# A change to a kernel

A Trainium2 kernel in raw Bass. Each change is traced through the code before it is run; then its result is given, and at the end why.

## The inputs

From the reference program:

~~~python
kernel_name = 'mk_vit_tower_d1_tok_img1024_r4_b8f14a'
~~~

The reference program's inputs, by name, type and shape:

~~~text
x: float32 [64, 3, 64, 64]
L0_tok_W: float32 [256, 768]
L0_tok_b: float32 [256]
L0_tok_pos_emb: float32 [16, 256]
L0_attn_W_DQ: float32 [128, 16]
L0_attn_W_UQ: float32 [16, 128]
L0_attn_W_DKV: float32 [256, 16]
L0_attn_W_UKV: float32 [32, 256]
L0_attn_W_QR: float32 [64, 16]
L0_attn_W_KR: float32 [64, 16]
L0_attn_W_O: float32 [16, 16]
L0_attn_q_norm_w: float32 [16]
L0_attn_k_norm_w: float32 [16]
L0_ffn_W1: float32 [4, 256, 1024]
L0_ffn_b1: float32 [4, 1024]
L0_ffn_W2: float32 [4, 1024, 256]
L0_ffn_b2: float32 [4, 256]
L0_ffn_Wu: float32 [256, 1]
L0_ffn_bu: float32 [1]
~~~

## The kernel

This version passes the check below. Parts that the changes do not touch are left out, as marked.

~~~python
from contextlib import ExitStack
import numpy as np
import concourse.bass as bass
from concourse import mybir
F32 = mybir.dt.float32
F32R = mybir.dt.float32r
BF16 = mybir.dt.bfloat16
FP16 = mybir.dt.float16
ALU = mybir.AluOpType
ACT = mybir.ActivationFunctionType
AXX = mybir.AxisListType.X
P = 128
D = 256
NC_ = D // P
H, HD = 16, 16
HC = P // HD
T = 16
IMGS = 64
TOK = IMGS * T
GROUPS = TOK // P
GI = P // T
HALF_GROUPS = GROUPS // 2
HT = TOK // 2
KF = 768 // P
E = 4
FF = 1024
FC = FF // P
CLS = 4
LN_EPS = 1e-5
RMS_EPS = 1.1920929e-07
SCALE = HD ** -0.5
MASKED = -1e30
LN3 = float(np.log(3.0))
PARTS = [(0, 0), (0, 1), (0, 2), (1, 0), (1, 1)]
THRESH = [None, -LN3, 0.0, LN3]
XR = 2
UNITS = [(0, 0), (1, 0), (0, 1), (1, 1), (2, 0), (2, 1), (3, 0), (3, 1)]
STAGES = 8
def attention_order():
    first, second = [], []
    start = {0: 0, 1: 0, 2: 1, 3: 1}
    for slot in range(STAGES + 1):
        first += [(slot - at, g) for g, at in start.items() if 0 <= slot - at < STAGES]
    start = {5: 2, 4: 0, 7: 8, 6: 6}
    for slot in range(2 * STAGES):
        second.append([(slot - at, g) for g, at in start.items() if 0 <= slot - at < STAGES])
    return first, second
FIRST, SECOND = attention_order()
ORDER = [("att", s, g) for s, g in FIRST]
_ffn = [(kind, n, fc) for n in range(len(UNITS)) for kind in ("layer1", "layer2") for fc in range(FC)]
for _slot, _items in enumerate(SECOND):
    _f = _ffn[2 * _slot:2 * _slot + 2]
    _a = [("att", s, g) for s, g in _items]
    ORDER += _a[:1] + _f[:1] + _a[1:2] + _f[1:] + _a[2:]
ORDER += _ffn[2 * len(SECOND):]
SPLIT = {8 + i: (i // 4, i % 4) for i in range(16)}
for _m, _n, _fc in ((4, 2, 0), (5, 3, 0), (6, 3, 4), (7, 4, 0)):
    for _q in range(4):
        SPLIT[ORDER.index(("layer2", _n, _fc + _q))] = (_m, _q)
SETUP = {}
_at = 0
for _n, _w in (("wdq", 128), ("wuq", 128), ("wdkv", 256), ("wuk", 256), ("wkr", 128), ("wqr", 128),
               ("wuv", 256), ("wo", 128), ("wk", 256), ("bias", 256)):
    SETUP[_n] = (_at, _at + _w)
    _at += _w
SETUP_W = _at
KEEP = {}
_at = 0
for _n, _w in (("pos", 256), ("wq", 256), ("wu", 256), ("b1", 32), ("bu", 1), ("ident", 128),
               ("block", HC), ("causal", T), ("eps", 1), ("power", 1)):
    KEEP[_n] = (_at, _at + _w)
    _at += _w
KEEP_W = _at
def build(nc, x, wtok, setup, keep, w1, w2, b2, out, h2s, ws):
    with ExitStack() as ctx:
        def sb(name, shape, dt=F32):
            return ctx.enter_context(nc.sbuf_tensor(name, shape, dt))
        def sem(name):
            return ctx.enter_context(nc.semaphore(name))
# ... lines 80 to 85 left out
        w1h = [sb(f"w1h{i}", [P, NC_, FF], F32R) for i in range(2)]
        w1l = [sb(f"w1l{i}", [P, NC_, FF], F32R) for i in range(2)]
        w2h = [sb(f"w2h{i}", [P, FC, D], F32R) for i in range(2)]
        w2l = [sb(f"w2l{i}", [P, FC, D], F32R) for i in range(2)]
        hid_h = sb("hid_h", [P, FC, HT], F32R)
        hid_l = sb("hid_l", [P, FC, HT], F32R)
        hid = sb("hid", [P, 2, HT])
        x2t_h = sb("x2t_h", [P, NC_, 2, HT], F32R)
        x2t_l = sb("x2t_l", [P, NC_, 2, HT], F32R)
# ... lines 95 to 102 left out
        sp16 = sb("sp16", [P, 4, 2, 2, P], FP16)
        kt3 = sb("kt3", [P, 4, 3, 2, P], BF16)
        v3 = sb("v3", [P, 4, 3, H, HD + 1], BF16)
        bd = sb("bd", [P, 2, 4, HC, P], FP16)
# ... lines 107 to 109 left out
        ssq = sb("ssq", [P, 4, 2 * H])
        rinv = sb("rinv", [P, 4, 2 * H])
# ... lines 112 to 117 left out
        wmix = sb("wmix", [P, GROUPS, 4])
        def kp(name):
            a, b = KEEP[name]
            return keep_sb[:, a:b]
        def st(name, rows=P):
            a, b = SETUP[name]
            return raw[0:rows, a:b]
        psum = ctx.enter_context(nc.psum_tensor("psum", [P, 8, 512], F32))
        bank = [psum[:, i, :] for i in range(8)]
        def pair(g):
            return (4, 6, 0, 2)[g] if g < HALF_GROUPS else 2 * (g % 2)
        def early(g):
            return bank[g] if g < HALF_GROUPS else bank[pair(g) + 1]
        def after(g):
            return bank[pair(g)]
        def proj_banks(g):
            return psum[:, pair(g):pair(g) + 2, :]
        ld_keep, ld_setup, ld_wtok, ld_b2 = sem("ld_keep"), sem("ld_setup"), sem("ld_wtok"), sem("ld_b2")
# ... lines 136 to 138 left out
        st_h2 = [sem(f"st_h2{i}") for i in range(4)]
        st_w = sem("st_w")
        st_out = sem("st_out")
        setup_pe, setup_u, setup_done, ones_ready = sem("setup_pe"), sem("setup_u"), sem("setup_done"), sem("ones_ready")
        patch_done, hnt_done, proj_done, qkt_done = sem("patch_done"), sem("hnt_done"), sem("proj_done"), sem("qkt_done")
        score_done, pt_done, ctx_done, x2t_done = sem("score_done"), sem("pt_done"), sem("ctx_done"), sem("x2t_done")
        stats_ready, std_ready, hn_ready, hnt_ready = sem("stats_ready"), sem("std_ready"), sem("hn_ready"), sem("hnt_ready")
        sq_ready, va_ready, vrest_ready, v_ready = sem("sq_ready"), sem("va_ready"), sem("vrest_ready"), sem("v_ready")
        ssq_ready, rms_ready, qk_ready = sem("ssq_ready"), sem("rms_ready"), sem("qk_ready")
        qka_ready, krest_ready, k_ready = sem("qka_ready"), sem("krest_ready"), sem("k_ready")
        qbd_ready, pbd_ready = sem("qbd_ready"), sem("pbd_ready")
        s_ready, p_ready, pta_ready = sem("s_ready"), sem("p_ready"), sem("pta_ready")
        stats2_ready, std2_ready, x2_ready = sem("stats2_ready"), sem("std2_ready"), sem("x2_ready")
        x2th_ready, x2tl_ready = sem("x2th_ready"), sem("x2tl_ready")
        z_ready, ez_ready, wmix_ready = sem("z_ready"), sem("ez_ready"), sem("wmix_ready")
        wh_ready, wl_ready = sem("wh_ready"), sem("wl_ready")
        l1_done, hid_ready, hidl_ready = sem("l1_done"), sem("hid_ready"), sem("hidl_ready")
        l2_done, acc_ready = sem("l2_done"), sem("acc_ready")
        bias_ready = sem("bias_ready")
        dve_chain, pool_chain = sem("dve_chain"), sem("pool_chain")
        def wslots(m):
            s = (m // 2) % 2
            hi, lo = ((w2h, w2l) if m % 2 else (w1h, w1l))
            return (hi[s][:, :, :].rearrange("p a b -> p (a b)"), lo[s][:, :, :].rearrange("p a b -> p (a b)"))
        def wait_slot_free(eng, m):
            e = m // 2
            if e >= 2:
                n = UNITS.index((e - 2, 1))
                if m % 2 == 0:
                    eng.wait_ge(l1_done, FC * (n + 1))
                else:
                    eng.wait_ge(l2_done, 2 * (n + 1))
        bd_uses = [(s, g) for _, s, g in [i for i in ORDER if i[0] == "att"] if s in (3, 5)]
        def bd_slot(s, g):
            return bd_uses.index((s, g)) % 2
        def wait_bd_free(eng, s, g):
            k = bd_uses.index((s, g)) - 2
            if k >= 0:
                s0, g0 = bd_uses[k]
                eng.wait_ge(score_done if s0 == 3 else ctx_done, g0 + 1)
        block = ctx.enter_context(nc.Block())
        @block.sync
        def _(sp):
            def load_x(g):
                if g >= XR:
                    sp.wait_ge(patch_done, g - XR + 1)
                sp.dma_start(xt[:, g % XR, :, :], x[g]).then_inc(ld_x[g % XR], 16)
            def load_raw(m):
                e = m // 2
                for q in range(4):
                    if m == 0:
                        if q == 0:
                            sp.wait_ge(setup_done, 1)
                    else:
                        sp.wait_ge(wl_ready, 4 * (m - 1) + q + 1)
                    dst = raw[:, q * 512:(q + 1) * 512]
                    if m % 2 == 0:
                        c, f = q // 2, (q % 2) * 512
                        sp.dma_start(dst, w1[e][c * P:(c + 1) * P, f:f + 512]).then_inc(ld_raw[q], 16)
                    else:
                        sp.dma_start(dst.rearrange("p (c f) -> p c f", c=2),
                                     w2[e][2 * q * P:2 * (q + 1) * P, :].rearrange("(c p) f -> p c f", p=P)
                                     ).then_inc(ld_raw[q], 16)
            def load_acc(hf):
                for gg in range(4):
                    sp.wait_ge(st_h2[gg], 16 * (hf + 1))
                sp.wait_ge(st_w, 16 * (hf + 1))
                rows = h2s[hf * HT:(hf + 1) * HT, :].rearrange("(b j i) d -> j b i d", j=CLS, i=4)
                wrows = ws[hf * HT:(hf + 1) * HT, :].rearrange("(b j i) d -> j b i d", j=CLS, i=4)
                for j in range(CLS):
                    sp.dma_start(acc[:, hf * CLS + j, :], rows[j]).then_inc(ld_acc[hf], 16)
                    sp.dma_start(wcls[:, hf * CLS + j, :], wrows[j]).then_inc(ld_acc[hf], 16)
            sp.dma_start(keep_sb[:, :], keep).then_inc(ld_keep, 16)
            sp.dma_start(raw[:, 0:SETUP_W], setup).then_inc(ld_setup, 16)
            load_x(0)
# ... lines 214 to 217 left out
            load_x(3)
            load_raw(1)
            sp.dma_start(b2_sb[:, :, :].rearrange("p e d -> p (e d)"), b2).then_inc(ld_b2, 16)
            load_x(4)
            load_raw(2)
            load_x(5)
            load_raw(3)
            load_x(6)
            load_acc(0)
            load_x(7)
            load_acc(1)
            for m in range(4, 2 * E):
                load_raw(m)
            orow = out.rearrange("b (i j) d -> j b i d", j=CLS)
            for hf in range(2):
                n = UNITS.index((E - 1, hf))
                for j in range(CLS):
                    sp.wait_ge(acc_ready, 2 * n + j // 2 + 1)
                    sp.dma_start(orow[j, hf * 32:(hf + 1) * 32], acc[:, hf * CLS + j, :]).then_inc(st_out, 16)
            sp.wait_ge(st_out, 16 * 2 * CLS)
        @block.tensor
        def _(pe):
            ident = kp("ident")
            def mm(o, a, b, first, last, group=True):
                return pe.matmul(o, a, b, start=first, stop=last, skip_group_check=not group)
            def setup_products():
                pe.wait_ge(ld_keep, 16)
                pe.wait_ge(ld_setup, 16)
                for c in range(2):
                    r = mm(bank[5][:, c * P:(c + 1) * P], st("wuv", HD)[:, c * P:(c + 1) * P], st("wo", HD), True, True)
                r.then_inc(setup_pe, 1)
                mm(bank[4][:, 0:P], st("wdq"), st("wuq"), True, True)
                for c in range(2):
                    mm(bank[4][:, P:2 * P], st("wdkv")[:, c * P:(c + 1) * P], st("wuk")[:, c * P:(c + 1) * P], c == 0, c == 1)
                mm(bank[4][:, 2 * P:3 * P], st("wkr", 64), st("wqr", 64), True, True)
                pe.wait_ge(setup_u, 1)
                for c in range(2):
                    r = mm(bank[4][:, 3 * P:4 * P], st("wdkv")[:, c * P:(c + 1) * P], u_sb[:, c, :], c == 0, c == 1)
                r.then_inc(setup_pe, 1)
            def step(s, g):
# ... lines 258 to 273 left out
                elif s == 2:
# ... lines 275 to 282 left out
                    r.then_inc(proj_done, 1)
                elif s == 3:
                    pe.wait_ge(qk_ready, g + 1)
                    pe.wait_ge(vrest_ready, g + 1)
                    for c in range(NC_):
                        pe.transpose(after(g)[:, c * P:(c + 1) * P], normed[:, gg, c * P:(c + 1) * P], ident)
                    for c in range(NC_):
                        r = pe.transpose(after(g)[:, (2 + c) * P:(3 + c) * P], kbuf[:, gg, c * P:(c + 1) * P], ident)
                    r.then_inc(qkt_done, 1)
                elif s == 4:
                    pe.wait_ge(qbd_ready, g + 1)
                    pe.wait_ge(k_ready, g + 1)
                    for c in range(NC_):
                        for b in range(GI):
                            o = (c * GI + b) * T
                            for n, (a, m) in enumerate(PARTS):
                                r = mm(after(g)[:, o:o + T], bd[:, bd_slot(3, g), 2 * a + c, b, :],
                                       kt3[:, gg, m, c, b * T:(b + 1) * T], n == 0, n == len(PARTS) - 1)
                    r.then_inc(score_done, 1)
                elif s == 5:
                    pe.wait_ge(p_ready, g + 1)
                    for c in range(NC_):
                        r = pe.transpose(after(g)[:, c * P:(c + 1) * P], kbuf[:, gg, c * P:(c + 1) * P], ident)
                    r.then_inc(pt_done, 1)
                elif s == 6:
                    pe.wait_ge(pbd_ready, g + 1)
                    pe.wait_ge(v_ready, g + 1)
                    for h in range(H):
                        c, hc = h // HC, h % HC
                        for n, (a, m) in enumerate(PARTS):
                            r = mm(after(g)[:, h * (HD + 1):(h + 1) * (HD + 1)], bd[:, bd_slot(5, g), 2 * a + c, hc, :],
                                   v3[:, gg, m, h, :], n == 0, n == len(PARTS) - 1)
                    r.then_inc(ctx_done, 1)
                else:
                    pe.wait_ge(x2_ready, g + 1)
                    for c in range(NC_):
                        r = pe.transpose(after(g)[:, c * P:(c + 1) * P], normed[:, gg, c * P:(c + 1) * P], ident)
                    r.then_inc(x2t_done, 1)
            def layer1(n, fc):
                e, hf = UNITS[n]
                k = n * FC + fc
                if fc == 0:
                    pe.wait_ge(wl_ready, 4 * (2 * e + 1))
                    pe.wait_ge(x2tl_ready, 4 * (hf + 1))
                if k >= 2:
                    pe.wait_ge(hid_ready, k - 1)
                f = slice(fc * P, (fc + 1) * P)
                ps = bank[4 + k % 2]
                for c in range(NC_):
                    mm(ps[:, :], w1h[e % 2][:, c, f], x2t_h[:, c, hf, :], c == 0, False)
                    mm(ps[:, :], w1h[e % 2][:, c, f], x2t_l[:, c, hf, :], False, False)
                    r = mm(ps[:, :], w1l[e % 2][:, c, f], x2t_h[:, c, hf, :], False, c == NC_ - 1)
                r.then_inc(l1_done, 1)
            def layer2(n, fc):
                e, hf = UNITS[n]
                if fc == 0:
                    pe.wait_ge(wl_ready, 4 * (2 * e + 2))
                    if n:
                        pe.wait_ge(acc_ready, 2 * n)
                pe.wait_ge(hidl_ready, n * FC + fc + 1)
                for j in range(CLS):
                    t = slice(j * P, (j + 1) * P)
                    o = bank[6 + j // 2][:, (j % 2) * D:(j % 2 + 1) * D]
                    mm(o, hid_h[:, fc, t], w2h[e % 2][:, fc, :], fc == 0 and j % 2 == 0, False, False)
                    mm(o, hid_h[:, fc, t], w2l[e % 2][:, fc, :], False, False, False)
                    r = mm(o, hid_l[:, fc, t], w2h[e % 2][:, fc, :], False, fc == FC - 1, False)
                    if fc == FC - 1 and j % 2:
                        r.then_inc(l2_done, 1)
            setup_products()
            for kind, a, b in ORDER:
                {"att": step, "layer1": layer1, "layer2": layer2}[kind](a, b)
        @block.scalar
        def _(act):
            def two(ap):
                return ap.rearrange("p (a b) -> p a b", a=2)
            def step(s, g):
                gg = g % 4
                if s == 1:
                    act.wait_ge(hnt_done, g + 1)
                    act.activation(tbuf[:, gg, :, :], two(early(g)[:, 0:D]), ACT.Copy).then_inc(hnt_ready, 1)
                elif s == 2:
                    act.wait_ge(proj_done, g + 1)
                    ps = proj_banks(g)
                    act.activation(nk[:, gg, :, :].rearrange("p a (c f) -> p c a f", c=NC_),
                                   ps[:, :, 0:2 * P].rearrange("p c (a f) -> p c a f", a=2),
                                   ACT.Square).then_inc(sq_ready, 1)
                    if g == 0:
                        act.wait_ge(ones_ready, 1)
                    act.activation(v3[:, gg, 0, :, 0:HD].rearrange("p (c h) d -> p c h d", c=NC_),
                                   ps[:, :, 3 * P:4 * P].rearrange("p c (h d) -> p c h d", h=HC),
                                   ACT.Copy).then_inc(va_ready, 1)
                    act.wait_ge(ssq_ready, g + 1)
                    if g == 0:
                        act.wait_ge(ld_keep, 16)
                    act.activation(rinv[:, gg, :], ssq[:, gg, :], ACT.Sqrt, bias=kp("eps")).then_inc(rms_ready, 1)
                elif s == 3:
                    act.wait_ge(qkt_done, g + 1)
                    act.activation(sp16[:, gg, 0, :, :], two(after(g)[:, 0:D]), ACT.Copy)
                    act.activation(kt3[:, gg, 0, :, :], two(after(g)[:, D:2 * D]), ACT.Copy).then_inc(qka_ready, 1)
                elif s == 4:
                    act.wait_ge(s_ready, g + 1)
                    act.activation(kbuf[:, gg, :], kbuf[:, gg, :], ACT.Exp).then_inc(p_ready, 1)
                elif s == 5:
                    act.wait_ge(pt_done, g + 1)
                    act.activation(sp16[:, gg, 0, :, :], two(after(g)[:, 0:D]), ACT.Copy).then_inc(pta_ready, 1)
                elif s == 6:
                    act.wait_ge(stats2_ready, g + 1)
                    act.dma_start(h2s[g * P:(g + 1) * P, :], hres[:, gg, :]).then_inc(st_h2[gg], 16)
                elif s == 7:
                    act.wait_ge(x2t_done, g + 1)
                    for c in range(NC_):
                        r = act.activation(
                            x2t_h[:, c, g // 4, :].rearrange("p (j g b i) -> p g b j i", j=CLS, g=4, i=4)[:, gg],
                            after(g)[:, c * P:(c + 1) * P].rearrange("p (b j i) -> p b j i", j=CLS, i=4), ACT.Copy)
                    r.then_inc(x2th_ready, 1)
            def routing(hf):
                gs = slice(4 * hf, 4 * hf + 4)
                act.wait_ge(z_ready, hf + 1)
                act.activation(ez[:, gs], zt[:, gs], ACT.Exp, scale=-1.0).then_inc(ez_ready, 1)
                act.wait_ge(wmix_ready, hf + 1)
                act.dma_start(ws[hf * HT:(hf + 1) * HT, :].rearrange("(g p) i -> p g i", p=P),
                              wmix[:, gs, :]).then_inc(st_w, 16)
            def split_hi(m, quarter):
                act.wait_ge(ld_raw[quarter], 16 * (m + 1))
                wait_slot_free(act, m)
                f = slice(quarter * 512, (quarter + 1) * 512)
                act.activation(wslots(m)[0][:, f], raw[:, f], ACT.Copy).then_inc(wh_ready, 1)
            def hidden(n, fc):
                e, _ = UNITS[n]
                k = n * FC + fc
                act.wait_ge(l1_done, k + 1)
                if k >= 2:
                    act.wait_ge(hidl_ready, k - 1)
                b1 = kp("b1")[:, e * FC + fc:e * FC + fc + 1]
                act.activation(hid_h[:, fc, :], bank[4 + k % 2][:, :], ACT.Relu, bias=b1)
                act.activation(hid[:, k % 2, :], bank[4 + k % 2][:, :], ACT.Relu, bias=b1).then_inc(hid_ready, 1)
            for at, (kind, a, b) in enumerate(ORDER):
                if kind == "att":
                    step(a, b)
                elif kind == "layer1":
                    hidden(a, b)
                if at in SPLIT:
                    split_hi(*SPLIT[at])
                if kind == "att" and a == STAGES - 1 and b % 4 == 3:
                    routing(b // 4)
        @block.gpsimd
        def _(pool):
            chained = [0]
            def link(ins):
                chained[0] += 1
                ins.then_inc(pool_chain, 1)
                pool.wait_ge(pool_chain, chained[0])
            def step(s, g):
                gg = g % 4
                if s == 0:
                    if g == 0:
                        pool.wait_ge(ld_keep, 16)
                    pool.wait_ge(stats_ready, g + 1)
                    rsqrt(g, std_ready)
                elif s == 6:
                    pool.wait_ge(stats2_ready, g + 1)
                    rsqrt(GROUPS + g, std2_ready)
                elif s == 2:
                    pool.wait_ge(vrest_ready, g + 1)
                    rest = tbuf[:, gg, :, :].rearrange("p c (h d) -> p (c h) d", d=HD)
                    link(pool.tensor_copy(v3[:, gg, 1, :, 0:HD], rest))
                    pool.tensor_tensor(v3[:, gg, 2, :, 0:HD], rest, v3[:, gg, 1, :, 0:HD], ALU.subtract).then_inc(v_ready, 1)
                elif s == 3:
                    pool.wait_ge(krest_ready, g + 1)
                    rest = kbuf[:, gg, :].rearrange("p (c t) -> p c t", c=NC_)
                    link(pool.tensor_copy(kt3[:, gg, 1, :, :], rest))
                    pool.tensor_tensor(kt3[:, gg, 2, :, :], rest, kt3[:, gg, 1, :, :], ALU.subtract).then_inc(k_ready, 1)
            def rsqrt(at, ready):
                r = rstd[:, at:at + 1]
                pool.tensor_tensor(r, r, kp("power"), ALU.pow).then_inc(ready, 1)
            def split_lo(m, quarter):
                pool.wait_ge(wh_ready, 4 * m + quarter + 1)
                hi, lo = wslots(m)
                f = slice(quarter * 512, (quarter + 1) * 512)
                pool.tensor_tensor(lo[:, f], raw[:, f], hi[:, f].bitcast(F32), ALU.subtract).then_inc(wl_ready, 1)
            link(pool.memset(v3[:, :, :, :, :].rearrange("p a b h d -> p (a b h d)"), 0.0))
            pool.memset(v3[:, :, 0, :, HD:HD + 1], 1.0).then_inc(ones_ready, 1)
# ... lines 465 to 470 left out
        def _(dve):
            chained = [0]
            def link(ins):
                chained[0] += 1
                ins.then_inc(dve_chain, 1)
                dve.wait_ge(dve_chain, chained[0])
            def setup_weights():
                dve.wait_ge(setup_pe, 1)
                dve.tensor_copy(u_sb, bank[5][:, 0:2 * P].rearrange("p (a b) -> p a b", a=2)).then_inc(setup_u, 1)
                dve.wait_ge(ld_keep, 16)
                link(dve.tensor_tensor(kp("pos"), kp("pos"), st("bias"), ALU.add))
                dve.wait_ge(setup_pe, 2)
                link(dve.tensor_tensor(wbd[:, :, :].rearrange("p n (h d) -> p n h d", h=HC),
                                       bank[4][:, :].rearrange("p (n h d) -> p n h d", n=4, h=HC),
                                       kp("block").unsqueeze(1).unsqueeze(3).to_broadcast([P, 4, HC, HD]), ALU.mult))
                link(dve.scalar_tensor_tensor(wbd[:, 2, :], wbd[:, 2, :], HD ** 0.5 * SCALE, kp("wq")[:, 0:P],
                                              ALU.mult, ALU.mult))
                dve.scalar_tensor_tensor(wqk, kp("wq"), HD * SCALE, st("wk"), ALU.mult, ALU.mult).then_inc(setup_done, 1)
            def stats(gg, at):
                link(dve.bn_stats(bnst[:, gg, :], hres[:, gg, :]))
                link(dve.bn_aggr(mv[:, at, :], bnst[:, gg, :]))
                return dve.tensor_scalar(rstd[:, at:at + 1], mv[:, at, 1:2], LN_EPS, None, ALU.add)
            def normalise(g, at, std, ready):
                gg = g % 4
                dve.wait_ge(std, g + 1)
                dve.tensor_scalar(normed[:, gg, :], hres[:, gg, :], mv[:, at, 0:1], rstd[:, at:at + 1],
                                  ALU.subtract, ALU.mult).then_inc(ready, 1)
            def spread_queries(g):
                a = sp16[:, g % 4, :, :, :].rearrange("p s c (b q) -> p (s c) b q", q=T)
                for h in range(HC):
                    r = dve.tensor_scalar(bd[:, bd_slot(3, g), :, :, h * T:(h + 1) * T], a, kp("block")[:, h:h + 1], None, ALU.mult)
                r.then_inc(qbd_ready, 1)
            def spread_probabilities(g):
                a = sp16[:, g % 4, :, :, :].rearrange("p s c (h q) -> p (s c) h q", q=T)
                for b in range(GI):
                    r = dve.tensor_scalar(bd[:, bd_slot(5, g), :, :, b * T:(b + 1) * T], a, kp("block")[:, b:b + 1], None, ALU.mult)
                r.then_inc(pbd_ready, 1)
            def heads(ap):
                return ap.rearrange("p (h d) -> p h d", d=HD)
            def chunked_heads(ap):
                return ap.rearrange("p c (h d) -> p c h d", d=HD)
            def norm_qk(g):
                gg = g % 4
                ps = proj_banks(g)
                dve.wait_ge(rms_ready, g + 1)
                link(dve.reciprocal(rinv[:, gg, :], rinv[:, gg, :]))
                rb = rinv[:, gg, :].rearrange("p (a c h) -> p c a h", c=NC_, a=2).unsqueeze(4).to_broadcast(
# ... lines 518 to 523 left out
                link(dve.tensor_tensor(kbuf[:, gg, :], kbuf[:, gg, :], wqk, ALU.mult))
                dve.tensor_tensor(kn2, kn2, ps[:, :, 2 * P:3 * P], ALU.add).then_inc(qk_ready, 1)
            def step(s, g):
                gg = g % 4
                if s == 0:
                    dve.wait_ge(patch_done, g + 1)
                    if g >= 4:
                        dve.wait_ge(st_h2[gg], 16)
                    link(dve.tensor_tensor(hres[:, gg, :], early(g)[:, 0:D], kp("pos"), ALU.add))
                    stats(gg, g).then_inc(stats_ready, 1)
                elif s == 2:
                    dve.wait_ge(sq_ready, g + 1)
                    dve.tensor_reduce(ssq[:, gg, :], nk[:, gg, :, :].rearrange("p a (h d) -> p (a h) d", d=HD),
                                      AXX, ALU.add).then_inc(ssq_ready, 1)
                    dve.wait_ge(va_ready, g + 1)
                    dve.tensor_tensor(chunked_heads(tbuf[:, gg, :, :]), chunked_heads(proj_banks(g)[:, :, 3 * P:4 * P]),
                                      v3[:, gg, 0, :, 0:HD].rearrange("p (c h) d -> p c h d", c=NC_),
                                      ALU.subtract).then_inc(vrest_ready, 1)
                elif s == 3:
                    dve.wait_ge(qka_ready, g + 1)
                    b2v = after(g)[:, :].rearrange("p (n c t) -> p n c t", n=2, c=NC_)
                    dve.tensor_tensor(kbuf[:, gg, :].rearrange("p (c t) -> p c t", c=NC_), b2v[:, 1], kt3[:, gg, 0, :, :],
                                      ALU.subtract).then_inc(krest_ready, 1)
                    link(dve.tensor_tensor(sp16[:, gg, 1, :, :], b2v[:, 0], sp16[:, gg, 0, :, :], ALU.subtract))
                    wait_bd_free(dve, s, g)
                    spread_queries(g)
                elif s == 4:
                    dve.wait_ge(score_done, g + 1)
                    sc = kbuf[:, gg, :].rearrange("p (a k) -> p a k", k=T)
                    link(dve.tensor_tensor(sc, after(g)[:, 0:D].rearrange("p (a k) -> p a k", k=T),
                                           kp("causal").unsqueeze(1).to_broadcast([P, 2 * GI, T]), ALU.add))
                    link(dve.tensor_reduce(mx[:, gg, :], sc, AXX, ALU.max))
                    dve.tensor_tensor(sc, sc, mx[:, gg, :].unsqueeze(2).to_broadcast([P, 2 * GI, T]),
                                      ALU.subtract).then_inc(s_ready, 1)
                elif s == 5:
                    dve.wait_ge(pta_ready, g + 1)
                    link(dve.tensor_tensor(sp16[:, gg, 1, :, :], after(g)[:, 0:D].rearrange("p (c t) -> p c t", c=NC_),
                                           sp16[:, gg, 0, :, :], ALU.subtract))
                    wait_bd_free(dve, s, g)
                    spread_probabilities(g)
                elif s == 6:
                    dve.wait_ge(ctx_done, g + 1)
                    cx = after(g)[:, 0:H * (HD + 1)].rearrange("p (h d) -> p h d", d=HD + 1)
                    link(dve.reciprocal(rsum[:, gg, :], cx[:, :, HD]))
                    link(dve.tensor_tensor(heads(kbuf[:, gg, :]), cx[:, :, 0:HD],
                                           rsum[:, gg, :].unsqueeze(2).to_broadcast([P, H, HD]), ALU.mult))
                    link(dve.tensor_tensor(hres[:, gg, :], hres[:, gg, :], kbuf[:, gg, :], ALU.add))
                    at = GROUPS + g
                    r = stats(gg, at)
                    r.then_inc(stats2_ready, 1)
                    dve.wait_ge(stats2_ready, g + 1)
                    dve.scalar_tensor_tensor(kbuf[:, gg, :], hres[:, gg, :], mv[:, at, 0:1], kp("wu"),
                                             ALU.subtract, ALU.mult, accum_out=zr[:, g:g + 1])
                elif s == 7:
                    dve.wait_ge(x2th_ready, g + 1)
                    for c in range(NC_):
                        def cols(t):
                            return t[:, c, g // 4, :].rearrange("p (j g b i) -> p g b j i", j=CLS, g=4, i=4)[:, gg]
                        r = dve.tensor_tensor(cols(x2t_l), after(g)[:, c * P:(c + 1) * P].rearrange(
                            "p (b j i) -> p b j i", j=CLS, i=4), cols(x2t_h).bitcast(F32), ALU.subtract)
                    r.then_inc(x2tl_ready, 1)
            def finish(s, g):
                if s == 0:
                    normalise(g, g, std_ready, hn_ready)
                elif s == 2:
                    norm_qk(g)
                elif s == 6:
                    normalise(g, GROUPS + g, std2_ready, x2_ready)
            def routing(hf):
                gs = slice(4 * hf, 4 * hf + 4)
                dve.wait_ge(x2_ready, 4 * (hf + 1))
                link(dve.tensor_tensor(zt[:, gs], zr[:, gs], rstd[:, GROUPS + 4 * hf:GROUPS + 4 * hf + 4], ALU.mult))
                dve.tensor_scalar(zt[:, gs], zt[:, gs], kp("bu"), None, ALU.add).then_inc(z_ready, 1)
                dve.wait_ge(ez_ready, hf + 1)
                link(dve.tensor_scalar(uu[:, gs], ez[:, gs], 1.0, None, ALU.add))
                link(dve.reciprocal(uu[:, gs], uu[:, gs]))
                for i in range(1, 4):
                    r = dve.tensor_scalar(wmix[:, gs, i], zt[:, gs], THRESH[i], 1.0 / (i + 1), ALU.is_gt, ALU.mult)
                link(r)
                for i in range(1, 4):
                    dve.tensor_tensor(wmix[:, gs, i], wmix[:, gs, i], uu[:, gs], ALU.mult)
                dve.tensor_copy(wmix[:, gs, 0], uu[:, gs]).then_inc(wmix_ready, 1)
            def hidden_lo(n, fc):
                k = n * FC + fc
                dve.wait_ge(hid_ready, k + 1)
                dve.tensor_tensor(hid_l[:, fc, :], hid[:, k % 2, :], hid_h[:, fc, :].bitcast(F32),
                                  ALU.subtract).then_inc(hidl_ready, 1)
            def weight(n, j):
                e, hf = UNITS[n]
                i = (e - j) % 4
                return wcls[:, hf * CLS + j, i:i + 1]
            def mix_bias(n):
                e, hf = UNITS[n]
                if e == 0:
                    dve.wait_ge(ld_acc[hf], 16 * 2 * CLS)
                    if hf == 0:
                        dve.wait_ge(ld_b2, 16)
                if n:
                    dve.wait_ge(acc_ready, 2 * n)
                for j in range(CLS):
                    a = acc[:, hf * CLS + j, :]
                    r = dve.scalar_tensor_tensor(a, b2_sb[:, e, :], weight(n, j), a, ALU.mult, ALU.add)
                r.then_inc(bias_ready, 1)
            def mix(n):
                _, hf = UNITS[n]
                dve.wait_ge(bias_ready, n + 1)
                for j in range(CLS):
                    if j % 2 == 0:
                        dve.wait_ge(l2_done, 2 * n + j // 2 + 1)
                    a = acc[:, hf * CLS + j, :]
                    r = dve.scalar_tensor_tensor(a, bank[6 + j // 2][:, (j % 2) * D:(j % 2 + 1) * D], weight(n, j), a,
                                                 ALU.mult, ALU.add)
                    if j % 2:
                        r.then_inc(acc_ready, 1)
# ... lines 638 to 660 left out
def kernel(**inputs):
# ... lines 662 to 669 left out
    def chunks(w):
        return w.reshape(2, P, -1).transpose(1, 0, 2).reshape(P, -1)
    def rows(v):
        return np.broadcast_to(v.reshape(1, -1), (P, v.size))
# ... lines 674 to 676 left out
    def put(t, where, name, v):
        s = where[name][0]
        t[:v.shape[0], s:s + v.shape[1]] = v
    put(setup, SETUP, "wdq", np.tile(at["W_DQ"], (1, HC)))
    put(setup, SETUP, "wuq", np.tile(at["W_UQ"].T, (1, HC)))
    put(setup, SETUP, "wdkv", chunks(np.tile(at["W_DKV"], (1, HC))))
    put(setup, SETUP, "wuk", chunks(np.tile(at["W_UKV"][:HD].T, (1, HC))))
    put(setup, SETUP, "wkr", np.tile(at["W_KR"], (1, HC)))
    put(setup, SETUP, "wqr", np.tile(at["W_QR"], (1, HC)))
    put(setup, SETUP, "wuv", at["W_UKV"][HD:])
    put(setup, SETUP, "wo", np.tile(at["W_O"].T, (1, HC)))
    put(setup, SETUP, "wk", rows(np.tile(at["k_norm_w"], H)))
# ... lines 689 to 692 left out
    put(keep, KEEP, "pos", np.tile(pos, (GI, 1)))
    put(keep, KEEP, "wq", rows(np.tile(at["q_norm_w"], H)))
# ... lines 695 to 707 left out
    aps = [nc.dram_tensor(n, v.shape, mybir.dt.from_np(v.dtype), kind="ExternalInput").ap() for n, v in arrays.items()]
    out = nc.dram_tensor("out", (IMGS, T, D), F32, kind="ExternalOutput").ap()
    h2s = nc.dram_tensor("h2_rows", (TOK, D), F32, kind="Internal").ap()
    ws = nc.dram_tensor("mix_rows", (TOK, 4), F32, kind="Internal").ap()
# ... lines 712 to 715 left out
~~~

## The check

Each version is built for the chip and then run in the instruction-level simulator with its race detector on. The run must end, and the outputs must be finite and agree with the reference within bounds. A version can fail by a data race, a semaphore race, a deadlock, NaN or inf, wrong values, a read of memory that it has not written, or a refusal by the build. The simulator fills memory that was never written with NaN and refuses most reads of bytes that still belong to an earlier tile.

## Change 1, to the kernel above

~~~diff
--- before.py
+++ after.py
@@ -34,7 +34,10 @@
 PARTS = [(0, 0), (0, 1), (0, 2), (1, 0), (1, 1)]
 THRESH = [None, -LN3, 0.0, LN3]
 XR = 2
-UNITS = [(0, 0), (1, 0), (0, 1), (1, 1), (2, 0), (2, 1), (3, 0), (3, 1)]
+LOADS = [0, 1, 2, 3, 0]
+UNITS = [(0, 0, 0), (1, 0, 1), (2, 0, 2), (1, 1, 1), (2, 1, 2), (3, 0, 3), (3, 1, 3), (0, 1, 4)]
+BESIDE = 3
+ACT_BLOCKS = 3
 STAGES = 8
 def attention_order():
     first, second = [], []
@@ -49,14 +52,15 @@
 ORDER = [("att", s, g) for s, g in FIRST]
 _ffn = [(kind, n, fc) for n in range(len(UNITS)) for kind in ("layer1", "layer2") for fc in range(FC)]
 for _slot, _items in enumerate(SECOND):
-    _f = _ffn[2 * _slot:2 * _slot + 2]
+    _f = _ffn[BESIDE * _slot:BESIDE * (_slot + 1)]
     _a = [("att", s, g) for s, g in _items]
     ORDER += _a[:1] + _f[:1] + _a[1:2] + _f[1:] + _a[2:]
-ORDER += _ffn[2 * len(SECOND):]
+ORDER += _ffn[BESIDE * len(SECOND):]
 SPLIT = {8 + i: (i // 4, i % 4) for i in range(16)}
-for _m, _n, _fc in ((4, 2, 0), (5, 3, 0), (6, 3, 4), (7, 4, 0)):
+for _m, _kind, _n, _fc in ((4, "layer2", 0, 4), (5, "layer1", 1, 4), (6, "layer2", 3, 0), (7, "layer2", 4, 0),
+                           (8, "layer2", 4, 4), (9, "layer2", 5, 0)):
     for _q in range(4):
-        SPLIT[ORDER.index(("layer2", _n, _fc + _q))] = (_m, _q)
+        SPLIT[ORDER.index((_kind, _n, _fc + _q))] = (_m, _q)
 SETUP = {}
 _at = 0
 for _n, _w in (("wdq", 128), ("wuq", 128), ("wdkv", 256), ("wuk", 256), ("wkr", 128), ("wqr", 128),
@@ -146,7 +150,8 @@
         sq_ready, va_ready, vrest_ready, v_ready = sem("sq_ready"), sem("va_ready"), sem("vrest_ready"), sem("v_ready")
         ssq_ready, rms_ready, qk_ready = sem("ssq_ready"), sem("rms_ready"), sem("qk_ready")
         qka_ready, krest_ready, k_ready = sem("qka_ready"), sem("krest_ready"), sem("k_ready")
-        qbd_ready, pbd_ready = sem("qbd_ready"), sem("pbd_ready")
+        qlo_ready, qbdv_ready, qbda_ready = sem("qlo_ready"), sem("qbdv_ready"), sem("qbda_ready")
+        plo_ready, pbdv_ready, pbda_ready = sem("plo_ready"), sem("pbdv_ready"), sem("pbda_ready")
         s_ready, p_ready, pta_ready = sem("s_ready"), sem("p_ready"), sem("pta_ready")
         stats2_ready, std2_ready, x2_ready = sem("stats2_ready"), sem("std2_ready"), sem("x2_ready")
         x2th_ready, x2tl_ready = sem("x2th_ready"), sem("x2tl_ready")
@@ -161,9 +166,8 @@
             hi, lo = ((w2h, w2l) if m % 2 else (w1h, w1l))
             return (hi[s][:, :, :].rearrange("p a b -> p (a b)"), lo[s][:, :, :].rearrange("p a b -> p (a b)"))
         def wait_slot_free(eng, m):
-            e = m // 2
-            if e >= 2:
-                n = UNITS.index((e - 2, 1))
+            if m // 2 >= 2:
+                n = max(i for i, unit in enumerate(UNITS) if unit[2] == m // 2 - 2)
                 if m % 2 == 0:
                     eng.wait_ge(l1_done, FC * (n + 1))
                 else:
@@ -171,6 +175,9 @@
         bd_uses = [(s, g) for _, s, g in [i for i in ORDER if i[0] == "att"] if s in (3, 5)]
         def bd_slot(s, g):
             return bd_uses.index((s, g)) % 2
+        def bd_block(s, g, i):
+            return (bd[:, bd_slot(s, g), :, :, i * T:(i + 1) * T],
+                    sp16[:, g % 4, :, :, :].rearrange("p s c (a q) -> p (s c) a q", q=T), kp("block")[:, i:i + 1])
         def wait_bd_free(eng, s, g):
             k = bd_uses.index((s, g)) - 2
             if k >= 0:
@@ -184,7 +191,7 @@
                     sp.wait_ge(patch_done, g - XR + 1)
                 sp.dma_start(xt[:, g % XR, :, :], x[g]).then_inc(ld_x[g % XR], 16)
             def load_raw(m):
-                e = m // 2
+                e = LOADS[m // 2]
                 for q in range(4):
                     if m == 0:
                         if q == 0:
@@ -225,12 +232,14 @@
             load_x(6)
             load_acc(0)
             load_x(7)
+            load_raw(4)
+            load_raw(5)
             load_acc(1)
-            for m in range(4, 2 * E):
+            for m in range(6, 2 * len(LOADS)):
                 load_raw(m)
             orow = out.rearrange("b (i j) d -> j b i d", j=CLS)
             for hf in range(2):
-                n = UNITS.index((E - 1, hf))
+                n = max(i for i, unit in enumerate(UNITS) if unit[1] == hf)
                 for j in range(CLS):
                     sp.wait_ge(acc_ready, 2 * n + j // 2 + 1)
                     sp.dma_start(orow[j, hf * 32:(hf + 1) * 32], acc[:, hf * CLS + j, :]).then_inc(st_out, 16)
@@ -290,7 +299,8 @@
                         r = pe.transpose(after(g)[:, (2 + c) * P:(3 + c) * P], kbuf[:, gg, c * P:(c + 1) * P], ident)
                     r.then_inc(qkt_done, 1)
                 elif s == 4:
-                    pe.wait_ge(qbd_ready, g + 1)
+                    pe.wait_ge(qbdv_ready, g + 1)
+                    pe.wait_ge(qbda_ready, g + 1)
                     pe.wait_ge(k_ready, g + 1)
                     for c in range(NC_):
                         for b in range(GI):
@@ -305,7 +315,8 @@
                         r = pe.transpose(after(g)[:, c * P:(c + 1) * P], kbuf[:, gg, c * P:(c + 1) * P], ident)
                     r.then_inc(pt_done, 1)
                 elif s == 6:
-                    pe.wait_ge(pbd_ready, g + 1)
+                    pe.wait_ge(pbdv_ready, g + 1)
+                    pe.wait_ge(pbda_ready, g + 1)
                     pe.wait_ge(v_ready, g + 1)
                     for h in range(H):
                         c, hc = h // HC, h % HC
@@ -319,33 +330,33 @@
                         r = pe.transpose(after(g)[:, c * P:(c + 1) * P], normed[:, gg, c * P:(c + 1) * P], ident)
                     r.then_inc(x2t_done, 1)
             def layer1(n, fc):
-                e, hf = UNITS[n]
+                _, hf, load = UNITS[n]
                 k = n * FC + fc
                 if fc == 0:
-                    pe.wait_ge(wl_ready, 4 * (2 * e + 1))
+                    pe.wait_ge(wl_ready, 4 * (2 * load + 1))
                     pe.wait_ge(x2tl_ready, 4 * (hf + 1))
                 if k >= 2:
                     pe.wait_ge(hid_ready, k - 1)
                 f = slice(fc * P, (fc + 1) * P)
                 ps = bank[4 + k % 2]
                 for c in range(NC_):
-                    mm(ps[:, :], w1h[e % 2][:, c, f], x2t_h[:, c, hf, :], c == 0, False)
-                    mm(ps[:, :], w1h[e % 2][:, c, f], x2t_l[:, c, hf, :], False, False)
-                    r = mm(ps[:, :], w1l[e % 2][:, c, f], x2t_h[:, c, hf, :], False, c == NC_ - 1)
+                    mm(ps[:, :], w1h[load % 2][:, c, f], x2t_h[:, c, hf, :], c == 0, False)
+                    mm(ps[:, :], w1h[load % 2][:, c, f], x2t_l[:, c, hf, :], False, False)
+                    r = mm(ps[:, :], w1l[load % 2][:, c, f], x2t_h[:, c, hf, :], False, c == NC_ - 1)
                 r.then_inc(l1_done, 1)
             def layer2(n, fc):
-                e, hf = UNITS[n]
+                _, hf, load = UNITS[n]
                 if fc == 0:
-                    pe.wait_ge(wl_ready, 4 * (2 * e + 2))
+                    pe.wait_ge(wl_ready, 4 * (2 * load + 2))
                     if n:
                         pe.wait_ge(acc_ready, 2 * n)
                 pe.wait_ge(hidl_ready, n * FC + fc + 1)
                 for j in range(CLS):
                     t = slice(j * P, (j + 1) * P)
                     o = bank[6 + j // 2][:, (j % 2) * D:(j % 2 + 1) * D]
-                    mm(o, hid_h[:, fc, t], w2h[e % 2][:, fc, :], fc == 0 and j % 2 == 0, False, False)
-                    mm(o, hid_h[:, fc, t], w2l[e % 2][:, fc, :], False, False, False)
-                    r = mm(o, hid_l[:, fc, t], w2h[e % 2][:, fc, :], False, fc == FC - 1, False)
+                    mm(o, hid_h[:, fc, t], w2h[load % 2][:, fc, :], fc == 0 and j % 2 == 0, False, False)
+                    mm(o, hid_h[:, fc, t], w2l[load % 2][:, fc, :], False, False, False)
+                    r = mm(o, hid_l[:, fc, t], w2h[load % 2][:, fc, :], False, fc == FC - 1, False)
                     if fc == FC - 1 and j % 2:
                         r.then_inc(l2_done, 1)
             setup_products()
@@ -371,10 +382,6 @@
                     act.activation(v3[:, gg, 0, :, 0:HD].rearrange("p (c h) d -> p c h d", c=NC_),
                                    ps[:, :, 3 * P:4 * P].rearrange("p c (h d) -> p c h d", h=HC),
                                    ACT.Copy).then_inc(va_ready, 1)
-                    act.wait_ge(ssq_ready, g + 1)
-                    if g == 0:
-                        act.wait_ge(ld_keep, 16)
-                    act.activation(rinv[:, gg, :], ssq[:, gg, :], ACT.Sqrt, bias=kp("eps")).then_inc(rms_ready, 1)
                 elif s == 3:
                     act.wait_ge(qkt_done, g + 1)
                     act.activation(sp16[:, gg, 0, :, :], two(after(g)[:, 0:D]), ACT.Copy)
@@ -395,6 +402,25 @@
                             x2t_h[:, c, g // 4, :].rearrange("p (j g b i) -> p g b j i", j=CLS, g=4, i=4)[:, gg],
                             after(g)[:, c * P:(c + 1) * P].rearrange("p (b j i) -> p b j i", j=CLS, i=4), ACT.Copy)
                     r.then_inc(x2th_ready, 1)
+            def spread(s, g):
+                wait_bd_free(act, s, g)
+                for i in range(ACT_BLOCKS):
+                    o, a, m = bd_block(s, g, i)
+                    r = act.activation(o, a, ACT.Copy, scale=m)
+                return r
+            def finish(s, g):
+                gg = g % 4
+                if s == 2:
+                    act.wait_ge(ssq_ready, g + 1)
+                    if g == 0:
+                        act.wait_ge(ld_keep, 16)
+                    act.activation(rinv[:, gg, :], ssq[:, gg, :], ACT.Sqrt, bias=kp("eps")).then_inc(rms_ready, 1)
+                elif s == 3:
+                    act.wait_ge(qlo_ready, g + 1)
+                    spread(s, g).then_inc(qbda_ready, 1)
+                elif s == 5:
+                    act.wait_ge(plo_ready, g + 1)
+                    spread(s, g).then_inc(pbda_ready, 1)
             def routing(hf):
                 gs = slice(4 * hf, 4 * hf + 4)
                 act.wait_ge(z_ready, hf + 1)
@@ -408,7 +434,7 @@
                 f = slice(quarter * 512, (quarter + 1) * 512)
                 act.activation(wslots(m)[0][:, f], raw[:, f], ACT.Copy).then_inc(wh_ready, 1)
             def hidden(n, fc):
-                e, _ = UNITS[n]
+                e, _, _ = UNITS[n]
                 k = n * FC + fc
                 act.wait_ge(l1_done, k + 1)
                 if k >= 2:
@@ -416,11 +442,20 @@
                 b1 = kp("b1")[:, e * FC + fc:e * FC + fc + 1]
                 act.activation(hid_h[:, fc, :], bank[4 + k % 2][:, :], ACT.Relu, bias=b1)
                 act.activation(hid[:, k % 2, :], bank[4 + k % 2][:, :], ACT.Relu, bias=b1).then_inc(hid_ready, 1)
+            held = None
             for at, (kind, a, b) in enumerate(ORDER):
+                if held and kind == "att" and held[1] == b:
+                    finish(*held)
+                    held = None
                 if kind == "att":
                     step(a, b)
                 elif kind == "layer1":
                     hidden(a, b)
+                if held:
+                    finish(*held)
+                    held = None
+                if kind == "att" and a in (2, 3, 5):
+                    held = (a, b)
                 if at in SPLIT:
                     split_hi(*SPLIT[at])
                 if kind == "att" and a == STAGES - 1 and b % 4 == 3:
@@ -495,16 +530,11 @@
                 dve.wait_ge(std, g + 1)
                 dve.tensor_scalar(normed[:, gg, :], hres[:, gg, :], mv[:, at, 0:1], rstd[:, at:at + 1],
                                   ALU.subtract, ALU.mult).then_inc(ready, 1)
-            def spread_queries(g):
-                a = sp16[:, g % 4, :, :, :].rearrange("p s c (b q) -> p (s c) b q", q=T)
-                for h in range(HC):
-                    r = dve.tensor_scalar(bd[:, bd_slot(3, g), :, :, h * T:(h + 1) * T], a, kp("block")[:, h:h + 1], None, ALU.mult)
-                r.then_inc(qbd_ready, 1)
-            def spread_probabilities(g):
-                a = sp16[:, g % 4, :, :, :].rearrange("p s c (h q) -> p (s c) h q", q=T)
-                for b in range(GI):
-                    r = dve.tensor_scalar(bd[:, bd_slot(5, g), :, :, b * T:(b + 1) * T], a, kp("block")[:, b:b + 1], None, ALU.mult)
-                r.then_inc(pbd_ready, 1)
+            def spread(s, g):
+                for i in range(ACT_BLOCKS, HC):
+                    o, a, m = bd_block(s, g, i)
+                    r = dve.tensor_scalar(o, a, m, None, ALU.mult)
+                return r
             def heads(ap):
                 return ap.rearrange("p (h d) -> p h d", d=HD)
             def chunked_heads(ap):
@@ -544,9 +574,11 @@
                     b2v = after(g)[:, :].rearrange("p (n c t) -> p n c t", n=2, c=NC_)
                     dve.tensor_tensor(kbuf[:, gg, :].rearrange("p (c t) -> p c t", c=NC_), b2v[:, 1], kt3[:, gg, 0, :, :],
                                       ALU.subtract).then_inc(krest_ready, 1)
-                    link(dve.tensor_tensor(sp16[:, gg, 1, :, :], b2v[:, 0], sp16[:, gg, 0, :, :], ALU.subtract))
+                    dve.tensor_tensor(sp16[:, gg, 1, :, :], b2v[:, 0], sp16[:, gg, 0, :, :],
+                                      ALU.subtract).then_inc(qlo_ready, 1)
                     wait_bd_free(dve, s, g)
-                    spread_queries(g)
+                    dve.wait_ge(qlo_ready, g + 1)
+                    spread(s, g).then_inc(qbdv_ready, 1)
                 elif s == 4:
                     dve.wait_ge(score_done, g + 1)
                     sc = kbuf[:, gg, :].rearrange("p (a k) -> p a k", k=T)
@@ -557,10 +589,11 @@
                                       ALU.subtract).then_inc(s_ready, 1)
                 elif s == 5:
                     dve.wait_ge(pta_ready, g + 1)
-                    link(dve.tensor_tensor(sp16[:, gg, 1, :, :], after(g)[:, 0:D].rearrange("p (c t) -> p c t", c=NC_),
-                                           sp16[:, gg, 0, :, :], ALU.subtract))
+                    dve.tensor_tensor(sp16[:, gg, 1, :, :], after(g)[:, 0:D].rearrange("p (c t) -> p c t", c=NC_),
+                                      sp16[:, gg, 0, :, :], ALU.subtract).then_inc(plo_ready, 1)
                     wait_bd_free(dve, s, g)
-                    spread_probabilities(g)
+                    dve.wait_ge(plo_ready, g + 1)
+                    spread(s, g).then_inc(pbdv_ready, 1)
                 elif s == 6:
                     dve.wait_ge(ctx_done, g + 1)
                     cx = after(g)[:, 0:H * (HD + 1)].rearrange("p (h d) -> p h d", d=HD + 1)
@@ -609,12 +642,12 @@
                 dve.tensor_tensor(hid_l[:, fc, :], hid[:, k % 2, :], hid_h[:, fc, :].bitcast(F32),
                                   ALU.subtract).then_inc(hidl_ready, 1)
             def weight(n, j):
-                e, hf = UNITS[n]
+                e, hf, _ = UNITS[n]
                 i = (e - j) % 4
                 return wcls[:, hf * CLS + j, i:i + 1]
             def mix_bias(n):
-                e, hf = UNITS[n]
-                if e == 0:
+                e, hf, _ = UNITS[n]
+                if n == min(i for i, unit in enumerate(UNITS) if unit[1] == hf):
                     dve.wait_ge(ld_acc[hf], 16 * 2 * CLS)
                     if hf == 0:
                         dve.wait_ge(ld_b2, 16)
@@ -625,7 +658,7 @@
                     r = dve.scalar_tensor_tensor(a, b2_sb[:, e, :], weight(n, j), a, ALU.mult, ALU.add)
                 r.then_inc(bias_ready, 1)
             def mix(n):
-                _, hf = UNITS[n]
+                _, hf, _ = UNITS[n]
                 dve.wait_ge(bias_ready, n + 1)
                 for j in range(CLS):
                     if j % 2 == 0:
~~~

### Trace

1. Hunks in the diff's order.
   - Constants: `LOADS`, `UNITS` triples (expert, half, load), `BESIDE = 3`, `ACT_BLOCKS = 3`.
   - `ORDER` takes three ffn items per slot. `SPLIT` places m = 4..9 anew.
   - Semaphores: `qbd_ready`/`pbd_ready` go. `qlo_ready`, `qbdv_ready`, `qbda_ready`, `plo_ready`, `pbdv_ready`, `pbda_ready` come.
   - `wait_slot_free` uses the last unit of a load. New `bd_block` returns views of bd, sp16 and block.
   - sync: `LOADS[m // 2]`, `load_raw(4)` and `load_raw(5)` before `load_acc(1)`, raw loads up to m = 9, output waits by last unit.
   - tensor: two waits at s 4 and s 6; `load % 2` picks the weight slot.
   - scalar: Sqrt moves to `finish`, `spread` writes bd blocks 0..2, and a `held` loop appears.
   - vector: `spread` writes blocks 3..7; `link` on the sp16 residue becomes qlo/plo; `mix_bias` waits at the first unit of a half.

2. ORDER and units. SECOND has 16 slots, so 48 ffn items sit beside attention: units 0, 1, 2, all half 0. Unit 3 = (1, 1, 1) follows (7,7), so `pe.wait_ge(x2tl_ready, 4 * (hf + 1))` = 8 is reachable. Second-half groups use banks 0..3, layer1 uses 4 and 5, layer2 uses 6 and 7. The first half's banks 4..7 are released by x2tl_ready 4, which unit 0 waits for. No bank is shared.

3. Weight slots by hand. `wslots` gives slot (m//2)%2, equal to load % 2.
   - Load 2 (m = 4): last unit of load 0 is index 0, so l1_done >= 8. m = 5: l2_done >= 2, both increments of unit 0.
   - Load 3: last unit of load 1 is index 3, so l1_done >= 32 and l2_done >= 8.
   - Load 4: last unit of load 2 is index 4, so l1_done >= 40 and l2_done >= 10.

   Positions: m = 6 at layer2(3,0..3) after all of unit 3's layer1; m = 7 at layer2(4,0..3) after unit 3's layer2; m = 8 at layer2(4,4..7); m = 9 at layer2(5,0..3) after unit 4. Each wait is met by work earlier in ORDER. Order of m is ascending, so the counts wh_ready 4m+q+1 match. Readers: unit 5 waits wl 28 and 32, unit 7 waits 36 and 40, unit 2 waits 20 and 24. Unit 3 rereads load 1 before load 3 may write. Closed.

4. Can the sync queue stall? `load_x(7)` needs patch_done 6, from (0,5) in slot 2. `load_raw(4)` needs wl 13..16, from m = 3 in FIRST. m = 4 is split at ffn items 12..15 (slots 4 and 5), which frees raw for `load_raw(5)` (wl 17..20), needed at ffn 20 (slot 6). `load_acc(1)` waits for all of st_h2 and st_w of half 1, and only m >= 6 and the output stand behind it; m = 6 is wanted in unit 3's layer2. Nothing wanted earlier is queued behind it.

5. Outputs and mixing. Half 0's last unit is 5, so acc_ready >= 11 and 12; half 1's is 7, so 15 and 16. `mix_bias` waits ld_acc[hf] at n = 0 and n = 3. Experts of half 1 are summed as 1, 2, 3, 0; `weight` uses e, b2 uses e, b1 uses e. All four occur once per half. Values agree up to rounding order.

6. bd shapes. `o` is [P,4,8,16] with three free dims; `a` is sp16 as [P,4,8,16]; `m` is a [P,1] fp32 column. The Trainium skill states that ACTIVATE takes scale as a per-partition pointer and works in fp32 inside, so Copy with scale gives the same masked product. All 8 blocks of T columns are written: 3 by scalar, 5 by vector. Both counts gate the matmuls.

7. Does scalar read sp16 before it is written? sp16[...,0] is written by scalar, and qka_ready follows on the next activation; vector waits it, writes sp16[...,1] and increments qlo_ready; scalar waits `qlo_ready, g + 1`. That chain orders both halves. At s 5, pta then plo does likewise. Vector's own read after its write is guarded by `dve.wait_ge(qlo_ready, g + 1)` in place of link.

8. Overwriting of sp16 and bd. Vector's next write of sp16[...,1] at s 5 waits pta_ready, later on scalar than its s 3 spread; scalar's next sp16 write waits pt_done, behind PE's qbda and qbdv waits. For bd, scalar itself calls `wait_bd_free`, e.g. (3,4), use 8, against (5,2): ctx_done >= 3. Two engines write disjoint 32-byte runs of one bd slot, so there is no shared byte.

9. Deadlock through `held`? FIRST positions run (4,0),(4,1),(3,2),(3,3),(5,0),(5,1),(4,2),(4,3). Scalar runs finish(3,2) after step(3,3), and finish(3,3) after step(5,0). Vector at (5,0) publishes plo, then waits score_done 3; PE reaches (4,2) after (5,1), which needs p_ready 2 from step(4,1): done. Vector at (5,1) waits score_done 4, which needs qbda 4 from finish(3,3), before scalar's step(5,1). Scalar's step(4,2) waits s_ready 3, reached after vector's (5,1). Finish(5,1) follows it, before PE's (6,1). No cycle.

10. The moved Sqrt is tighter. After (2,3) comes (4,0): scalar's step(4,0) waits s_ready 1 from vector, then finish(2,3) gives rms_ready 4. Were vector to run norm_qk(3) before its own step(4,0), the two would wait on each other. The vector loop is among the left-out lines. Its separate `step` and `finish` already treat s 2 as postponed work, the same split scalar now adopts. Printed lines show no cycle; an unseen one is not assumed.

11. SECOND. (2,6) is followed by (7,5): step(7,5) needs x2_ready 6 from vector's finish(6,5), several items back. (3,6) is followed by (2,7), and PE's (4,6) needs qbda 7 only after f0. (2,4) is followed by layer1(0,7), whose hidl 6 is older. Score_done uses rise as groups 4, 5, 6, 7, in slots 4, 6, 10, 12. No held item survives: (7,7) is the last attention item.

12. Removed waits. ld_keep at g 0 moves with Sqrt into finish(2,0), before any scalar read of block or b1. The scalar finish touches SBUF only, so no new PSUM pair arises. Four extra semaphores net stay below the 256 on the core, of which some are reserved.

13. Weighing. No fault found. The riskiest new access is scalar's write of bd, closed by `wait_bd_free(act, s, g)` and `pe.wait_ge(qbda_ready, g + 1)`. The residual risk is the unseen vector loop of step 10. The forecast is a pass.

Verdict before the run: it passes the check (chance of passing: 82 in 100).

### Result

The version passed the check.

## Why change 1 passed

A near version deadlocked:

~~~text
DeadlockException: Deadlock detected!
simulate(): machine quiescent with 23 timeline(s) still parked — deadlock:
  core 0 I-115: parked on SemWait { wait: SyncWait { sync_type: semaphore, id: 112, ant_name: Some("st_h20"), wait_mode: sem_ge_imm, wait_value: Some(32), wait_reg: None }, receive_overhead_ns: 0 }
  core 0 I-1258: parked on SemWait { wait: SyncWait { sync_type: semaphore, id: 151, ant_name: Some("p_ready"), wait_mode: sem_ge_imm, wait_value: Some(5), wait_reg: None }, receive_overhead_ns: 29 }
[cut]
~~~

From that version to this one:

~~~diff
--- before.py
+++ after.py
@@ -233,6 +233,8 @@
             load_acc(0)
             load_x(7)
+            load_raw(4)
+            load_raw(5)
             load_acc(1)
-            for m in range(4, 2 * len(LOADS)):
+            for m in range(6, 2 * len(LOADS)):
                 load_raw(m)
             orow = out.rearrange("b (i j) d -> j b i d", j=CLS)
~~~

The change could most easily have broken in the sync queue's order. `load_acc(1)` waits for `st_h2` and `st_w` of half 1, while scalar needs raw weights before it can produce them. `load_raw(4)` and `load_raw(5)` stand ahead of `load_acc(1)`, and that keeps it right.

With `BESIDE` 3, ffn item 12, layer2(0,4), comes before (4,4) in slot 4, and `SPLIT` places `split_hi(4, 0)` there. Scalar waits `ld_raw[0]` >= 80, which only `load_raw(4)` supplies. In the near version that load stood behind `load_acc(1)`. Its message fits: I-115 waits `st_h20` >= 32, whose second 16 comes from scalar's DMA at (6,4). I-1258 waits `p_ready` >= 5, which scalar's step(4,4) should give; it is likely tensor's step(5,4). The message prints no parked `split_hi`, so scalar's place is read from the code.

Moving `load_raw(4)` alone would likely not do (not run). The m = 5 split begins at item 20 in slot 6, before (6,5), (6,6) and (6,7), which `load_acc(1)` also awaits. m = 6 starts at item 56, after all attention, so it may stay behind.

The rule comes from the code: a queue that waits in order must not put a wait ahead of the load that wait depends on.

On a chip. No chip run of this version is shown, and a pass in the simulator leaves that open.

The trace in hindsight. Step 4 decided it: the wl waits 13..16 and 17..20, items 12..15 in slots 4 and 5, and item 20 in slot 6 all recount correctly, and it saw that only m >= 6 and the output stand behind `load_acc(1)`. Step 13 named scalar's bd write as the riskiest access, while the near version's run shows the load order to be the fragile place. Step 10 rested on the left-out vector loop, and step 4's `wl_ready` on the left-out Pool loop; the pass settles both doubts for the simulator.

To carry over. When more work is interleaved with a phase and its loads share one in-order queue, check every blocking wait on that queue: nothing queued behind it may be needed, through any other engine, to satisfy it.
